# A change to a kernel

A Trainium2 kernel in raw Bass. Each change is traced through the code before it is run; then its result is given, and at the end why.

## The inputs

From the reference program:

~~~python
kernel_name = 'mk_rec_standalone_d1_rec_r8_704400'
_drawn_inputs = setup_inputs
def setup_inputs(seed: int=0):
    np.random.seed(seed)
    _w = jnp.asarray
    def _rec_inputs():
        import jax
        import jax.numpy as jnp
        _rk = jax.random.key(seed)
        r_inputs = -0.00103678 + 1.00048 * jax.random.normal(jax.random.fold_in(_rk, 1), (512, 40, 16), jnp.float32)
        return r_inputs
    r_inputs = _rec_inputs()
    def _L0_rec_setup():
        import jax, jax.numpy as jnp
        import numpy as np
        B, M, D = (256, 40, 16)
        UNITS = [100, 100, 100]
        W_SCALE = 0.05
        key = jax.random.key(seed)
        ks = jax.random.split(key, 6)
        inputs = jax.random.normal(ks[0], (B, M, D), dtype=jnp.float32)
        W0 = jax.random.normal(ks[1], (M, M, UNITS[0]), dtype=jnp.float32) * W_SCALE
        W1 = jax.random.normal(ks[2], (M, UNITS[0], UNITS[1]), dtype=jnp.float32) * W_SCALE
        W2 = jax.random.normal(ks[3], (M, UNITS[1], UNITS[2]), dtype=jnp.float32) * W_SCALE
        b0 = jnp.zeros((UNITS[0],), dtype=jnp.float32)
        b1 = jnp.zeros((UNITS[1],), dtype=jnp.float32)
        b2 = jnp.zeros((UNITS[2],), dtype=jnp.float32)
        lin_w = jax.random.normal(ks[4], (sum(UNITS), 1), dtype=jnp.float32) * W_SCALE
        lin_b = jnp.zeros((1,), dtype=jnp.float32)
        return {'inputs': inputs, 'W0': W0, 'W1': W1, 'W2': W2, 'b0': b0, 'b1': b1, 'b2': b2, 'lin_w': lin_w, 'lin_b': lin_b}
    _L0_rec_all = _L0_rec_setup()
    _L0_rec_in = {k: v for k, v in _L0_rec_all.items() if k in ('W0', 'W1', 'W2', 'b0', 'b1', 'b2', 'lin_w', 'lin_b')}
    del _L0_rec_all
    return {'r_inputs': r_inputs, 'L0_rec_W0': _L0_rec_in['W0'], 'L0_rec_W1': _L0_rec_in['W1'], 'L0_rec_W2': _L0_rec_in['W2'], 'L0_rec_b0': _L0_rec_in['b0'], 'L0_rec_b1': _L0_rec_in['b1'], 'L0_rec_b2': _L0_rec_in['b2'], 'L0_rec_lin_w': _L0_rec_in['lin_w'], 'L0_rec_lin_b': _L0_rec_in['lin_b']}
def setup_inputs(seed=0):
    import zlib
    import numpy as np
    out = dict(_drawn_inputs(seed))
    spreads = {'L0_rec_b0': (0.0, 0.1), 'L0_rec_b1': (0.0, 0.292), 'L0_rec_b2': (0.0, 0.294)}
    factors = {}
    for name, (base, spread) in spreads.items():
        noise = np.random.default_rng([zlib.crc32(name.encode()), seed]).standard_normal(out[name].shape)
        drawn = base * np.exp(spread * noise) if base else spread * noise
        out[name] = jnp.asarray(drawn.astype(out[name].dtype))
    for name, factor in factors.items():
        out[name] = (out[name] * factor).astype(out[name].dtype)
    return out
~~~

## The kernel

This version passes the check below.

~~~python
from contextlib import ExitStack
import concourse.bass as bass
from concourse import mybir
B, M, D = 512, 40, 16
H = 100
F = M + 1
J = H + 1
T = 3
C = (F // 2 + 1) // T
K = T * F
U = D // 2
N = 2 * B
NCH = U * C
SLOTS = 2 * C
GATHER_AT = 3
LAG = 8
BODY = 2 * C
GI = 5
NG = M // GI + 1
DR = 64
DW = F + 2 + 3 * (C - 1)
SEL = (1, 2, 3, 5, 6, 8)
W1_CUTS = (0, 2, 4, 6, NG)
SMALL = DR + H + 3 + 128 + T * (C - 1)
LOW_AT = 64
XS = LOW_AT + F + 1
WARM, WARM_2 = 30, 4
WQ_AT = (8, 9)
GATHER = [(side, t, i0, n) for i0, n in ((0, 32), (32, F - 32)) for t in range(T) for side in range(2)]
POOL_GATHERS = 3
VP = 4
VK = M // VP
WC_CUTS = (0, 1, 3, C)
WQ_CUTS = (0, 2, C)
def build(nc, xa, xw, w0_pairs, w1x, w2h, small, out):
    fp32, f32r = mybir.dt.float32, mybir.dt.float32r
    ALU, ACT = mybir.AluOpType, mybir.ActivationFunctionType
    with ExitStack() as ctx:
        def sb(name, shape, dt=fp32):
            return ctx.enter_context(nc.sbuf_tensor(name, shape, dt))
        def sem(name):
            return ctx.enter_context(nc.semaphore(name))
        z_high = sb("z_high", [128, SLOTS, N], f32r)
        z_low = sb("z_low", [128, SLOTS, N], f32r)
        xb_z = sb("xb_z", [128, C, N])
        x_a = sb("x_a", [128, 2, N])
        wc_high = sb("wc_high", [128, C * J], f32r)
        wc_low = sb("wc_low", [128, C * J], f32r)
        wq_high = sb("wq_high", [128, C * J], f32r)
        wq_low = sb("wq_low", [128, C * J], f32r)
        pair_sb = sb("pair_sb", [128, 2, C * J])
        w2_d = sb("w2_d", [112, F * J])
        w1_post = sb("w1_post", [112, F * J])
        v_kh = sb("v_kh", [H, M])
        small_sb = sb("small_sb", [112, SMALL])
        select_r = sb("select_r", [XS, 128 + T * (C - 1)], f32r)
        const_sb = sb("const_sb", [1, 1])
        ones = sb("ones", [J, 1])
        warm_sb = sb("warm_sb", [128, B], mybir.dt.bfloat16)
        acc = sb("acc", [J, N])
        out_sb = sb("out_sb", [1, B])
        v_sb = small_sb[0:J, 0:DR]
        lw3_rows = small_sb[0:H, DR:DR + H]
        lw3, b2 = (small_sb[0:H, DR + H + i:DR + H + i + 1] for i in range(2))
        linb = small_sb[0:1, DR + H + 2:DR + H + 3]
        select_sb = small_sb[0:XS, DR + H + 3:]
        x_split = z_high[:, SLOTS - 1, :]
        c1_sb = [w1_post[0:J, i * N:(i + 1) * N] for i in range(2)]
        prod = w1_post[0:J, 2 * N:3 * N]
        c1_ps = [ctx.enter_context(nc.psum_tensor(f"c1_ps{i}", [128, N], fp32)) for i in range(2)]
        q_ps = [ctx.enter_context(nc.psum_tensor(f"q_ps{i}", [128, N], fp32)) for i in range(2)]
        sel_ps = dict(zip(SEL, (c1_ps[1], c1_ps[0], c1_ps[1], q_ps[0], q_ps[1], q_ps[0])))
        const_ps = q_ps[0][0:1, 0:1]
        warm_ps = q_ps[1][:, 0:B]
        d_ps = [t[:, h * B:(h + 1) * B] for t in (q_ps[1], q_ps[0]) for h in range(2)]
        out_ps = c1_ps[0][0:1, 0:B]
        d_dram = nc.dram_tensor("d_dram", [DR, DW * J], fp32, kind="Internal")
        xb_loaded = [sem(f"xb_loaded{c}") for c in range(C)]
        xa_loaded = [sem(f"xa_loaded{i}") for i in range(2)]
        w0_loaded = sem("w0_loaded")
        w1_loaded = [sem(f"w1_loaded{i}") for i in range(len(W1_CUTS) - 1)]
        w2_loaded = [sem(f"w2_loaded{i}") for i in range(VP)]
        small_loaded, selected = sem("small_loaded"), sem("selected")
        d_stored = sem("d_stored")
        dpair_loaded = [sem("dpair_loaded_sp"), sem("dpair_loaded_pool")]
        out_stored = sem("out_stored")
        w2_scaled, w2_scaled_pool = sem("w2_scaled"), sem("w2_scaled_pool")
        v_summed, v_copied = sem("v_summed"), sem("v_copied")
        const_done = sem("const_done")
        const_copied = sem("const_copied")
        dgroup_done, dgroup_copied = sem("dgroup_done"), sem("dgroup_copied")
        wc_sums, wc_highs, wc_ready = sem("wc_sums"), sem("wc_highs"), sem("wc_ready")
        wq_sums, wq_highs, wq_ready = sem("wq_sums"), sem("wq_highs"), sem("wq_ready")
        filled, equals_cleared = sem("filled"), sem("equals_cleared")
        z_done, high_done, low_done = sem("z_done"), sem("high_done"), sem("low_done")
        c1_done, c1_psum_free, c1_copied = sem("c1_done"), sem("c1_psum_free"), sem("c1_copied")
        z_slots_free, q_psum_free = sem("z_slots_free"), sem("q_psum_free")
        xa_high, xa_split = sem("xa_high"), sem("xa_split")
        acc_done = sem("acc_done")
        last_q_done = sem("last_q_done")
        last_done, total_done, out_ready = sem("last_done"), sem("total_done"), sem("out_ready")
        block = ctx.enter_context(nc.Block())
        def w2_piece(i):
            return w2_d[0:H, i * VK * H:(i + 1) * VK * H].rearrange("h (k g) -> h k g", g=H)
        lw3_piece = lw3_rows.unsqueeze(1).to_broadcast([H, VK, H])
        def d_rows(row, column, n, chunks, row_step, chunk_step):
            return bass.AP(tensor=d_dram, offset=(row * DW + column) * J,
                           ap=[[row_step * J, n], [chunk_step * J, chunks], [1, J]])
        def gather_d(eng, pieces, loaded):
            eng.wait_ge(equals_cleared, 1)
            eng.wait_ge(d_stored, 16 * 4)
            for side, t, i0, n in pieces:
                p, a, b = F * t + i0, i0 - t + 2, i0 + 2
                c0 = 1 if side == 1 and t == 0 else 0
                src = d_rows(a, b, n, C, DW + 1, T) if side == 0 else d_rows(b + T * c0, a, n, C - c0, DW + 1, T * DW)
                eng.dma_start(pair_sb[p:p + n, side, c0 * J:].rearrange("p (c j) -> p c j", j=J), src
                              ).then_inc(loaded, 16)
        @block.sync
        def _(sp):
            def load_xa(u, par):
                sp.dma_start(x_a[:, par, :], xa[:, bass.ds(u * N, N)]).then_inc(xa_loaded[par], 16)
            def load_xb(u, c):
                sp.dma_start(xb_z[:, c, :], xw[T * c:T * c + 128, bass.ds(u * N, N)]).then_inc(xb_loaded[c], 16)
            def load_w0():
                sp.dma_start(pair_sb[:, :, :], w0_pairs).then_inc(w0_loaded, 16)
            def load_w2(i):
                cols = slice(i * VK * H, (i + 1) * VK * H)
                sp.dma_start(w2_d[:, cols], w2h[:, cols]).then_inc(w2_loaded[i], 16)
            def load_w1(i):
                cols = slice(W1_CUTS[i] * GI * J, min(W1_CUTS[i + 1] * GI, F) * J)
                sp.dma_start(w1_post[:, cols], w1x[:, cols]).then_inc(w1_loaded[i], 16)
            sp.dma_start(small_sb[:, :], small).then_inc(small_loaded, 16)
            for i in range(VP):
                load_w2(i)
            load_xa(0, 0)
            load_xb(0, 0)
            for i in range(len(W1_CUTS) - 1):
                load_w1(i)
            load_w0()
            def store_d(column, i, n, rows=DR):
                sp.dma_start(d_dram[0:rows, column * J:(column + n) * J], w2_d[0:rows, i * J:(i + n) * J]
                             ).then_inc(d_stored, 16)
            load_xb(0, 4)
            sp.wait_ge(dgroup_copied, 4)
            store_d(2, 0, 4 * GI)
            store_d(F + 2, 0, T * (C - 1), 48)
            load_xa(1, 1)
            sp.wait_ge(dgroup_copied, NG)
            store_d(2 + 4 * GI, 4 * GI, F - 4 * GI)
            store_d(0, F - 2, 2)
            for c in range(C):
                if c == GATHER_AT:
                    gather_d(sp, GATHER[:-POOL_GATHERS], dpair_loaded[0])
                if C + c not in SEL:
                    sp.wait_ge(low_done, c + 1)
                    load_xb(1, c)
            with sp.Fori(0, U // 2 - 1) as it:
                for par in range(2):
                    u = it * 2 + (2 + par)
                    sp.wait_ge(z_done, (it * 2 + (1 + par)) * C)
                    load_xa(u, par)
                    for c in range(C):
                        sp.wait_ge(low_done, (it * 2 + (1 + par)) * C + (c + 1))
                        load_xb(u, c)
            sp.wait_ge(out_ready, 1)
            sp.dma_start(out, out_sb[:, :]).then_inc(out_stored, 16)
            sp.wait_ge(out_stored, 16)
        @block.vector
        def _(dve):
            def scale_w2(i):
                dve.wait_ge(w2_loaded[i], 16)
                nc.vector.tensor_tensor(w2_piece(i), w2_piece(i), lw3_piece, ALU.mult).then_inc(w2_scaled, 1)
            def sum_v(i, scaled, n):
                dve.wait_ge(scaled, n)
                nc.vector.tensor_reduce(out=v_kh[:, i * VK:(i + 1) * VK], in_=w2_piece(i), op=ALU.add,
                                        axis=mybir.AxisListType.X).then_inc(v_summed, 1)
            def form(it, m):
                u, c = divmod(m, C)
                dve.wait_ge(xa_loaded[u % 2], it * 16 + 16 * (u // 2 + 1))
                if m in SEL:
                    dve.wait_ge(selected, SEL.index(m) + 1)
                    x_b = sel_ps[m][0:K, :]
                else:
                    dve.wait_ge(xb_loaded[c], it * 32 + 16 * (u + 1 - sum(k % C == c for k in SEL)))
                    x_b = xb_z[0:K, c, :]
                nc.vector.tensor_tensor(xb_z[0:K, c, :], x_a[0:K, u % 2, :], x_b, ALU.mult).then_inc(z_done, 1)
            def split(it, m):
                c = m % C
                dve.wait_ge(high_done, it * BODY + (m + 1))
                dve.wait_ge(z_slots_free, it * BODY + (m + 1))
                nc.vector.tensor_tensor(z_low[0:K, m % SLOTS, :], xb_z[0:K, c, :],
                                        z_high[0:K, m % SLOTS, :].bitcast(fp32), ALU.subtract).then_inc(low_done, 1)
            def product(it, u):
                dve.wait_ge(z_slots_free, it * BODY + (SLOTS + C * (u + 1)))
                dve.wait_ge(c1_copied, it * 2 + (u + 1))
                dve.wait_ge(acc_done, it * 2 + (u + 1))
                nc.vector.tensor_tensor(prod, q_ps[u % 2][0:J, :], c1_sb[u % 2], ALU.mult).then_inc(q_psum_free, 1)
                dve.wait_ge(q_psum_free, it * 2 + (u + 3))
                nc.vector.tensor_tensor(acc[:, :], acc[:, :], prod, ALU.add).then_inc(acc_done, 1)
            def last_product(h):
                cols = slice(h * B, (h + 1) * B)
                nc.vector.tensor_tensor(prod[:, cols], q_ps[1][0:J, cols], c1_sb[1][:, cols],
                                        ALU.mult).then_inc(last_done, 1)
            def steps(it, m0):
                for m in range(m0, m0 + BODY):
                    form(it, m)
                    if m > 0:
                        if m >= 20 and (m - 20) % C == 0:
                            product(it, (m - 20) // C)
                        split(it, m - 1)
            dve.wait_ge(small_loaded, 16)
            scale_w2(0)
            sum_v(0, w2_scaled, 1)
            scale_w2(1)
            sum_v(1, w2_scaled, 2)
            scale_w2(3)
            sum_v(2, w2_scaled_pool, 1)
            sum_v(3, w2_scaled, 3)
            steps(0, 0)
            with dve.Fori(0, NCH // BODY - 1) as it:
                steps(it, BODY)
            split(0, NCH - 1)
            product(0, U - 2)
            dve.wait_ge(acc_done, U)
            nc.vector.tensor_tensor(acc[:, 0:B], acc[:, 0:B], acc[:, B:N], ALU.add).then_inc(acc_done, 1)
            dve.wait_ge(c1_copied, U)
            dve.wait_ge(acc_done, U)
            for h in range(2):
                dve.wait_ge(last_q_done, h + 1)
                last_product(h)
        @block.scalar
        def _(act):
            def round_high(it, m):
                act.wait_ge(z_done, it * BODY + (m + 1))
                act.wait_ge(z_slots_free, it * BODY + (m + 1))
                nc.scalar.activation(z_high[0:K, m % SLOTS, :], xb_z[0:K, m % C, :], ACT.Copy).then_inc(high_done, 1)
            def copy_c1(it, u):
                act.wait_ge(c1_done, it * 2 + (u + 1))
                if u >= 1:
                    act.wait_ge(q_psum_free, it * 2 + (u + 1))
                nc.scalar.activation(c1_sb[u % 2], c1_ps[u % 2][0:J, :], ACT.Copy).then_inc(c1_copied, 1)
                act.wait_ge(c1_copied, it * 2 + (u + 1))
                act.sem_inc(c1_psum_free, 1)
            def copy_v():
                act.wait_ge(v_summed, VP)
                nc.scalar.activation(v_sb[0:H, 0:1], v_kh[:, M - 1:M], ACT.Copy)
                nc.scalar.activation(v_sb[0:H, 2:2 + M], v_kh[:, :], ACT.Copy)
                nc.scalar.activation(v_sb[0:H, F + 2:DR], v_kh[:, 0:DR - F - 2], ACT.Copy).then_inc(v_copied, 1)
            def copy_d(g):
                n = (GI if g < NG - 1 else 1) * J
                act.wait_ge(dgroup_done, g + 1)
                nc.scalar.activation(w2_d[0:DR, g * GI * J:g * GI * J + n], d_ps[g % 4][0:DR, 0:n],
                                     ACT.Copy).then_inc(dgroup_copied, 1)
            def weights_high(i, cuts, sums, high, highs):
                cols = slice(cuts[i] * J, cuts[i + 1] * J)
                act.wait_ge(sums, i + 1)
                nc.scalar.activation(high[0:K, cols], pair_sb[0:K, 0, cols], ACT.Copy).then_inc(highs, 1)
            act.wait_ge(const_done, 1)
            nc.scalar.activation(const_sb[:, :], const_ps, ACT.Identity, bias=linb,
                                 scale=float(D)).then_inc(const_copied, 1)
            nc.scalar.activation(select_r[:, :], select_sb, ACT.Copy)
            act.wait_ge(xa_loaded[0], 16)
            nc.scalar.activation(x_split[0:XS], x_a[0:XS, 0, :], ACT.Copy).then_inc(xa_high, 1)
            copy_v()
            round_high(0, 0)
            copy_d(0)
            round_high(0, 1)
            for g in range(1, 4):
                copy_d(g)
            round_high(0, 2)
            copy_d(4)
            weights_high(0, WC_CUTS, wc_sums, wc_high, wc_highs)
            copy_d(5)
            round_high(0, 3)
            copy_d(6)
            copy_d(7)
            copy_d(8)
            weights_high(1, WC_CUTS, wc_sums, wc_high, wc_highs)
            weights_high(2, WC_CUTS, wc_sums, wc_high, wc_highs)
            act.wait_ge(dgroup_copied, NG)
            for m in range(4, BODY):
                if m == SEL[-1]:
                    act.wait_ge(z_done, SEL[-1] + 1)
                    act.sem_inc(q_psum_free, 2)
                    act.sem_inc(c1_psum_free, 2)
                if m == 20 - LAG:
                    copy_c1(0, 0)
                for i in range(len(WQ_CUTS) - 1):
                    if WQ_AT[i] == m:
                        weights_high(i, WQ_CUTS, wq_sums, wq_high, wq_highs)
                round_high(0, m)
            with act.Fori(0, NCH // BODY - 1) as it:
                for m in range(BODY, 2 * BODY):
                    if (m - 20 + LAG) % C == 0:
                        copy_c1(it, (m - 20 + LAG) // C)
                    round_high(it, m)
            copy_c1(0, U - 1)
            act.wait_ge(total_done, 1)
            nc.scalar.activation(out_sb[:, :], out_ps, ACT.Identity, bias=const_sb[0:1, 0:1]).then_inc(out_ready, 1)
        @block.gpsimd
        def _(pool):
            nc.gpsimd.memset(ones[:, :], 1.0)
            nc.gpsimd.memset(warm_sb[:, :], 0.0).then_inc(filled, 1)
            nc.gpsimd.memset(acc[:, :], 0.0).then_inc(acc_done, 1)
            nc.gpsimd.sem_inc(z_slots_free, SLOTS)
            def weights(cuts, high, low, sums, highs, ready):
                for i in range(len(cuts) - 1):
                    cols = slice(cuts[i] * J, cuts[i + 1] * J)
                    nc.gpsimd.tensor_tensor(pair_sb[0:K, 0, cols], pair_sb[0:K, 0, cols], pair_sb[0:K, 1, cols],
                                            ALU.add).then_inc(sums, 1)
                    low_half(i, cuts, high, low, highs, ready)
            def low_half(i, cuts, high, low, highs, ready):
                cols = slice(cuts[i] * J, cuts[i + 1] * J)
                pool.wait_ge(highs, i + 1)
                nc.gpsimd.tensor_tensor(low[0:K, cols], pair_sb[0:K, 0, cols], high[0:K, cols].bitcast(fp32),
                                        ALU.subtract).then_inc(ready, 1)
            pool.wait_ge(small_loaded, 16)
            pool.wait_ge(w2_loaded[2], 16)
            nc.gpsimd.tensor_tensor(w2_piece(2), w2_piece(2), lw3_piece, ALU.mult).then_inc(w2_scaled_pool, 1)
            pool.wait_ge(w2_scaled_pool, 1)
            pool.wait_ge(xa_high, 1)
            nc.gpsimd.tensor_tensor(x_split[LOW_AT:XS], x_a[LOW_AT:XS, 0, :], x_split[LOW_AT:XS].bitcast(fp32),
                                    ALU.subtract).then_inc(xa_split, 1)
            pool.wait_ge(xa_split, 1)
            pool.wait_ge(w0_loaded, 16)
            weights(WC_CUTS, wc_high, wc_low, wc_sums, wc_highs, wc_ready)
            pool.wait_ge(wc_ready, len(WC_CUTS) - 1)
            nc.gpsimd.memset(pair_sb[0:F, 1, 0:J], 0.0).then_inc(equals_cleared, 1)
            gather_d(pool, GATHER[-POOL_GATHERS:], dpair_loaded[1])
            pool.wait_ge(dpair_loaded[0], 16 * (len(GATHER) - POOL_GATHERS))
            pool.wait_ge(dpair_loaded[1], 16 * POOL_GATHERS)
            weights(WQ_CUTS, wq_high, wq_low, wq_sums, wq_highs, wq_ready)
        @block.tensor
        def _(pe):
            def chunk_products(ps, high, low, m):
                c, slot = m % C, m % SLOTS
                for k, (w, z) in enumerate(((high, z_high), (low, z_high), (high, z_low))):
                    for h in range(2):
                        last = nc.tensor.matmul(ps[0:J, h * B:(h + 1) * B], w[0:K, c * J:(c + 1) * J],
                                                z[0:K, slot, h * B:(h + 1) * B],
                                                start=(c == 0 and k == 0), stop=(c == C - 1 and k == 2))
                return last
            def half(ps, high, low, m, h):
                c, slot, cols = m % C, m % SLOTS, slice(h * B, (h + 1) * B)
                for k, (w, z) in enumerate(((high, z_high), (low, z_high), (high, z_low))):
                    last = nc.tensor.matmul(ps[0:J, cols], w[0:K, c * J:(c + 1) * J], z[0:K, slot, cols],
                                            start=False, stop=(k == 2))
                return last
            def c1_chunk(it, m):
                u, c = divmod(m, C)
                if m == 0:
                    pe.wait_ge(z_done, SEL[1] + 1)
                if m in WC_CUTS[:-1]:
                    pe.wait_ge(wc_ready, WC_CUTS.index(m) + 1)
                pe.wait_ge(high_done, it * BODY + (m + 1))
                pe.wait_ge(low_done, it * BODY + (m + 1))
                if c == 0 and u >= 1:
                    pe.wait_ge(c1_psum_free, it * 2 + (u + 1))
                last = chunk_products(c1_ps[u % 2], wc_high, wc_low, m)
                if c == C - 1:
                    last.then_inc(c1_done, 1)
            def q_chunk(it, m):
                u, c = divmod(m, C)
                if m in WQ_CUTS[:-1]:
                    pe.wait_ge(wq_ready, WQ_CUTS.index(m) + 1)
                if c == 0:
                    pe.wait_ge(q_psum_free, it * 2 + (u + 1))
                chunk_products(q_ps[u % 2], wq_high, wq_low, m).then_inc(z_slots_free, 1)
            def select_xb(m):
                u, c = divmod(m, C)
                if u == 0:
                    pe.wait_ge(xa_split, 1)
                else:
                    pe.wait_ge(xa_loaded[u], 16)
                for h in range(2):
                    cols = slice(h * B, (h + 1) * B)
                    w, x = (select_r, x_split[0:XS, cols]) if u == 0 else (select_sb[0:F], x_a[0:F, u, cols])
                    last = nc.tensor.matmul(sel_ps[m][:, cols], w[:, T * c:T * c + 128], x, start=True, stop=True)
                last.then_inc(selected, 1)
            def constant():
                nc.tensor.matmul(const_ps, lw3, b2, start=True, stop=True
                                 ).then_inc(const_done, 1)
            def d_group(g):
                n = (GI if g < NG - 1 else 1) * J
                if g == 0:
                    pe.wait_ge(v_copied, 1)
                    pe.wait_ge(const_copied, 1)
                if g in W1_CUTS:
                    pe.wait_ge(w1_loaded[W1_CUTS.index(g)], 16)
                if g >= 4:
                    pe.wait_ge(dgroup_copied, g - 3)
                nc.tensor.matmul(d_ps[g % 4][0:DR, 0:n], v_sb[:, :], w1_post[0:J, g * GI * J:g * GI * J + n],
                                 start=True, stop=True).then_inc(dgroup_done, 1)
            pe.wait_ge(small_loaded, 16)
            constant()
            pe.wait_ge(filled, 1)
            for _ in range(WARM):
                nc.tensor.matmul(warm_ps, warm_sb[:, 0:128], warm_sb[:, :], start=True, stop=True)
            for _ in range(WARM_2):
                nc.tensor.matmul(warm_ps, warm_sb[:, 0:128], warm_sb[:, :], start=True, stop=True)
            select_xb(1)
            for g in range(NG):
                d_group(g)
                if g == 1:
                    select_xb(2)
                if g == 3:
                    pe.wait_ge(z_done, 2)
                    select_xb(3)
            c1_chunk(0, 0)
            pe.wait_ge(dgroup_copied, NG)
            select_xb(5)
            select_xb(6)
            for m in range(1, LAG):
                if m == 4:
                    pe.wait_ge(z_done, 6)
                    select_xb(8)
                c1_chunk(0, m)
            whole = (NCH - LAG) // BODY
            with pe.Fori(0, whole) as it:
                for m in range(LAG, LAG + BODY):
                    q_chunk(it, m - LAG)
                    c1_chunk(it, m)
            for m in range(LAG + whole * BODY, NCH):
                q_chunk(0, m - LAG)
                c1_chunk(0, m)
            for m in range(NCH - LAG, NCH - 1):
                q_chunk(0, m)
            pe.wait_ge(acc_done, U + 1)
            pe.wait_ge(c1_psum_free, U + 2)
            nc.tensor.matmul(out_ps, ones[:, :], acc[:, 0:B], start=True, stop=False)
            for h in range(2):
                half(q_ps[1], wq_high, wq_low, NCH - 1, h).then_inc(last_q_done, 1)
            for h in range(2):
                pe.wait_ge(last_done, h + 1)
                last = nc.tensor.matmul(out_ps, ones[:, :], prod[:, h * B:(h + 1) * B], start=False, stop=(h == 1))
            last.then_inc(total_done, 1)
def kernel(r_inputs, L0_rec_W0, L0_rec_W1, L0_rec_W2, L0_rec_b0, L0_rec_b1, L0_rec_b2, L0_rec_lin_w, L0_rec_lin_b):
    import numpy as np
    import concourse.bacc as bacc
    from concourse.bass_utils import run_bass_kernel_spmd
    x, w0, w1, w2, b0, b1, b2, lw, lb = (np.asarray(a) for a in (
        r_inputs, L0_rec_W0, L0_rec_W1, L0_rec_W2, L0_rec_b0, L0_rec_b1, L0_rec_b2, L0_rec_lin_w, L0_rec_lin_b))
    f = x.dtype
    xt = np.ones((F, D * B), f)
    xt[:M] = x.transpose(1, 2, 0).reshape(M, D * B)
    p = np.arange(128)
    xa = np.ascontiguousarray(xt[(p % F - p // F) % F])
    xw = np.ascontiguousarray(xt[np.arange(128 + T * (C - 1)) % F])
    full = np.zeros((F, F, J), f)
    full[:M, :M, :H] = w0
    full[M, M, :H] = b0
    full[M, M, H] = 1
    rows = np.arange(K)
    a = (rows % F - rows // F) % F
    w0_pairs = np.zeros((128, 2, C, J), f)
    for c in range(C):
        b = (rows + T * c) % F
        w0_pairs[:K, 0, c] = full[a, b]
        w0_pairs[:K, 1, c] = full[b, a]
    w0_pairs[:F, 1, 0] = 0
    w1x = np.zeros((112, F, J), f)
    w1x[:H, :M, :H] = w1.transpose(2, 0, 1)
    w1x[:H, M, H] = b1
    w1x[H, M, :H] = lw[:H, 0]
    w2h = np.zeros((112, M, H), f)
    w2h[:H] = w2.transpose(1, 0, 2)
    small = np.zeros((112, SMALL), f)
    small[:H, [1, F + 1]] = lw[H:2 * H]
    small[H, [1, F + 1]] = 1
    small[:H, DR:DR + H] = lw[2 * H:, 0]
    small[:H, DR + H] = lw[2 * H:, 0]
    small[:H, DR + H + 1] = b2
    small[0, DR + H + 2] = lb[0]
    feature = (p % F - p // F) % F
    for first, n in ((0, F), (LOW_AT, 2 * F - LOW_AT), (2 * F + 1, XS - 2 * F - 1)):
        small[first:first + n, DR + H + 3:] = feature[first:first + n, None] == np.arange(128 + T * (C - 1)) % F
    arrays = {
        "xa": xa, "xw": xw, "w0_pairs": w0_pairs.reshape(128, 2, C * J), "w1x": w1x.reshape(112, F * J),
        "w2h": w2h.reshape(112, M * H), "small": small,
    }
    nc = bacc.Bacc("TRN2", target_bir_lowering=False, num_devices=1)
    args = {n: nc.dram_tensor(n, v.shape, mybir.dt.from_np(v.dtype), kind="ExternalInput").ap()
            for n, v in arrays.items()}
    out = nc.dram_tensor("out", (1, B), mybir.dt.float32, kind="ExternalOutput").ap()
    build(nc, out=out, **args)
    r = run_bass_kernel_spmd(nc, [arrays], core_ids=[0])
    return r.results[0]["out"].reshape(B, 1)
~~~

## The check

Each version is built for the chip and then run in the instruction-level simulator with its race detector on. The run must end, and the outputs must be finite and agree with the reference within bounds. A version can fail by a data race, a semaphore race, a deadlock, NaN or inf, wrong values, a read of memory that it has not written, or a refusal by the build. The simulator fills memory that was never written with NaN and refuses most reads of bytes that still belong to an earlier tile. The race detector takes semaphore waits and drains, with what follows from them, as order. Queue order serves between TensorE's matmuls and transposes, except in the row-tile case below; on another engine it does not order a compute instruction's write after an earlier compute instruction's read, whatever the distance. It also counts as data races, when nothing orders them, two engines on one PSUM bank and 32-partition quadrant, reads included; two matmuls from different row tiles of one tiling mode into one bank and quadrant; and two Pool instructions in which different Q7 cores both read or both write the same 16 partitions, the cores being counted from each operand's start partition. A wait on an engine's compute instruction covers its earlier compute instructions. Most reads of SBUF or PSUM bytes last written under another tensor's name are refused, padding included.

## Change 1, to the kernel above

~~~diff
--- before.py
+++ after.py
@@ -25,12 +25,13 @@
 LOW_AT = 64
 XS = LOW_AT + F + 1
 WARM, WARM_2 = 30, 4
-WQ_AT = (8, 9)
+WQ_AT = (9, 10)
 GATHER = [(side, t, i0, n) for i0, n in ((0, 32), (32, F - 32)) for t in range(T) for side in range(2)]
 POOL_GATHERS = 3
 VP = 4
 VK = M // VP
 WC_CUTS = (0, 1, 3, C)
+LAST_COLUMNS = (slice(0, B), slice(B, B + B // 2), slice(B + B // 2, N))
 WQ_CUTS = (0, 2, C)
 def build(nc, xa, xw, w0_pairs, w1x, w2h, small, out):
     fp32, f32r = mybir.dt.float32, mybir.dt.float32r
@@ -197,8 +198,7 @@
                 nc.vector.tensor_tensor(prod, q_ps[u % 2][0:J, :], c1_sb[u % 2], ALU.mult).then_inc(q_psum_free, 1)
                 dve.wait_ge(q_psum_free, it * 2 + (u + 3))
                 nc.vector.tensor_tensor(acc[:, :], acc[:, :], prod, ALU.add).then_inc(acc_done, 1)
-            def last_product(h):
-                cols = slice(h * B, (h + 1) * B)
+            def last_product(cols):
                 nc.vector.tensor_tensor(prod[:, cols], q_ps[1][0:J, cols], c1_sb[1][:, cols],
                                         ALU.mult).then_inc(last_done, 1)
             def steps(it, m0):
@@ -225,9 +225,9 @@
             nc.vector.tensor_tensor(acc[:, 0:B], acc[:, 0:B], acc[:, B:N], ALU.add).then_inc(acc_done, 1)
             dve.wait_ge(c1_copied, U)
             dve.wait_ge(acc_done, U)
-            for h in range(2):
-                dve.wait_ge(last_q_done, h + 1)
-                last_product(h)
+            for i, cols in enumerate(LAST_COLUMNS):
+                dve.wait_ge(last_q_done, i + 1)
+                last_product(cols)
         @block.scalar
         def _(act):
             def round_high(it, m):
@@ -276,9 +276,10 @@
             copy_d(7)
             copy_d(8)
             weights_high(1, WC_CUTS, wc_sums, wc_high, wc_highs)
+            round_high(0, 4)
             weights_high(2, WC_CUTS, wc_sums, wc_high, wc_highs)
             act.wait_ge(dgroup_copied, NG)
-            for m in range(4, BODY):
+            for m in range(5, BODY):
                 if m == SEL[-1]:
                     act.wait_ge(z_done, SEL[-1] + 1)
                     act.sem_inc(q_psum_free, 2)
@@ -340,11 +341,11 @@
                                                 z[0:K, slot, h * B:(h + 1) * B],
                                                 start=(c == 0 and k == 0), stop=(c == C - 1 and k == 2))
                 return last
-            def half(ps, high, low, m, h):
-                c, slot, cols = m % C, m % SLOTS, slice(h * B, (h + 1) * B)
-                for k, (w, z) in enumerate(((high, z_high), (low, z_high), (high, z_low))):
-                    last = nc.tensor.matmul(ps[0:J, cols], w[0:K, c * J:(c + 1) * J], z[0:K, slot, cols],
-                                            start=False, stop=(k == 2))
+            def last_q(m, cols):
+                c, slot = m % C, m % SLOTS
+                for k, (w, z) in enumerate(((wq_high, z_high), (wq_low, z_high), (wq_high, z_low))):
+                    last = nc.tensor.matmul(q_ps[1][0:J, cols], w[0:K, c * J:(c + 1) * J], z[0:K, slot, cols],
+                                            start=False, stop=(c == C - 1 and k == 2 and cols.stop % B == 0))
                 return last
             def c1_chunk(it, m):
                 u, c = divmod(m, C)
@@ -423,16 +424,20 @@
             for m in range(LAG + whole * BODY, NCH):
                 q_chunk(0, m - LAG)
                 c1_chunk(0, m)
-            for m in range(NCH - LAG, NCH - 1):
+            for m in range(NCH - LAG, NCH - 2):
                 q_chunk(0, m)
+            last_q(NCH - 2, LAST_COLUMNS[0])
+            last_q(NCH - 1, LAST_COLUMNS[0]).then_inc(last_q_done, 1)
             pe.wait_ge(acc_done, U + 1)
             pe.wait_ge(c1_psum_free, U + 2)
             nc.tensor.matmul(out_ps, ones[:, :], acc[:, 0:B], start=True, stop=False)
-            for h in range(2):
-                half(q_ps[1], wq_high, wq_low, NCH - 1, h).then_inc(last_q_done, 1)
-            for h in range(2):
-                pe.wait_ge(last_done, h + 1)
-                last = nc.tensor.matmul(out_ps, ones[:, :], prod[:, h * B:(h + 1) * B], start=False, stop=(h == 1))
+            last_q(NCH - 2, slice(B, N))
+            last_q(NCH - 1, LAST_COLUMNS[1]).then_inc(last_q_done, 1)
+            last_q(NCH - 1, LAST_COLUMNS[2]).then_inc(last_q_done, 1)
+            for i, cols in enumerate(LAST_COLUMNS):
+                pe.wait_ge(last_done, i + 1)
+                last = nc.tensor.matmul(out_ps[:, cols.start % B:(cols.stop - 1) % B + 1], ones[:, :], prod[:, cols],
+                                        start=False, stop=(i == len(LAST_COLUMNS) - 1))
             last.then_inc(total_done, 1)
 def kernel(r_inputs, L0_rec_W0, L0_rec_W1, L0_rec_W2, L0_rec_b0, L0_rec_b1, L0_rec_b2, L0_rec_lin_w, L0_rec_lin_b):
     import numpy as np
~~~

### Trace

**1. Hunks in diff order.** Constants: C=7, K=123, U=8, N=1024, NCH=56, SLOTS=BODY=14, B=512, J=101.
- `WQ_AT` goes (8, 9) to (9, 10): ACT order of `weights_high` for wq against `round_high`.
- `LAST_COLUMNS` is new: 0:512, 512:768, 768:1024.
- `last_product(cols)` touches `prod`, `q_ps[1]`, `c1_sb[1]`, `last_done`. It now runs three times, waiting for `last_q_done` 1, 2, 3.
- ACT: `round_high(0, 4)` moves ahead of `weights_high(2, ...)`, and the loop starts at 5.
- `half` becomes `last_q`: `q_ps[1]`, chunk m, columns, with a new `stop` rule.
- PE tail: chunk 54 leaves `q_chunk`; chunks 54 and 55 go through `last_q`; three `out_ps` products replace two.

**2. WQ_AT: can ACT, Pool and PE wait in a ring?** ACT now does `round_high(0, 8)` before wq part 0, and `round_high(0, 9)` before part 1. The first needs `z_done` 9, so form(8), so `selected` 6, which `select_xb(8)` supplies at m=4 of the PE prologue, before `q_chunk(0)`. The second needs form(9) and `xb_loaded[2]`. SP issues `load_xb(1, 2)` after `low_done` 3 and before the gather at c=3. Neither depends on `wq_ready`. Pool's second wq sum follows `wq_highs` 1, given at m=9, so `wq_sums` 2 arrives for m=10. Slots 8 and 9 are below the initial 14 of `z_slots_free`. No ring.

**3. The moved `round_high(0, 4)`.** It waits for `z_done` 5. DVE reaches form(4) after split(2), which needs `high_done` 3, given by `round_high(0, 2)` earlier on ACT. Form(3) needs `selected` 3 from PE after g==3, with `z_done` 2. Form(4) needs `xb_loaded[4]` at 16, and `load_xb(0, 4)` stands before every SP wait. `weights_high(2)` waits for `wc_sums` 3, which Pool gives after `wc_highs` 2 from the earlier `weights_high(1)`. No ring here either. The wait `act.wait_ge(dgroup_copied, NG)` still stands before the `sem_inc` pair at m=8, so releasing the q_ps banks still follows ACT's copies. `round_high(0, 4)` writes only `z_high` slot 4 and touches no PSUM. Every m from 0 to 13 is still rounded once, in order.

**4. Count of `z_slots_free`.** `q_chunk` now covers 0..53, so the total is 14+54=68. The largest wait is `product(0, U - 2)`: 14+7·7=63. The last slot wait is 56. No wait needs the removed increment.

**5. Are chunks 54 and 55 accumulated correctly?** Chunk 54 has c=5, slot 12; chunk 55 has c=6, slot 13; both belong to u=7, hence `q_ps[1]`. `q_chunk(49)` has c=0 and starts both 512-column halves, after `q_psum_free` 8. Columns 0:512 receive 54 and 55. Columns 512:1024 receive 54, then 55 in two pieces of 256. Each column gets each term once, with `start=False`. `high_done` and `low_done` 56 were waited for in `c1_chunk(0, 55)`. The arithmetic is complete.

**6. The waits before `out_ps`.** `acc_done` reaches 1 (memset) + 7 products + 1 fold = 9 = U+1. `c1_psum_free` reaches 2+8=10. `product(6)` needs `z_slots_free` 63, given by chunk 48, already issued. DVE's fold does not depend on `last_q_done`. These waits are met.

**7. First piece, bank by bank.** Each PSUM tensor is 128 by 1024 fp32, 4 KiB per partition, two banks; four such tensors fill the 16 KiB. `last_q(NCH - 1, LAST_COLUMNS[0]).then_inc(last_q_done, 1)` gives 1. DVE then reads `q_ps[1]` columns 0:512, its first bank. PE meanwhile writes `out_ps` (first bank of `c1_ps[0]`) and `q_ps[1]` columns 512:1024 (second bank). The banks are disjoint, so this overlap is sound.

**8. Second piece: does the same hold?** PE issues, with nothing between:
`last_q(NCH - 1, LAST_COLUMNS[1]).then_inc(last_q_done, 1)`
`last_q(NCH - 1, LAST_COLUMNS[2]).then_inc(last_q_done, 1)`
The first completes columns 512:768, bytes 2048..3071, and sets the semaphore to 2. The second writes columns 768:1024, bytes 3072..4095. Both lie in the second 2 KiB bank of `q_ps[1]`, on partitions 0:101, all four quadrants. DVE does `dve.wait_ge(last_q_done, i + 1)` with i=1, value 2, then reads `q_ps[1][0:J, 512:768]`. Is there a wait that holds PE's three matmuls back until this read ends, or holds the read until value 3? PE's next wait is `pe.wait_ge(last_done, i + 1)`, after those matmuls are issued. DVE's wait for 3 comes only before its third product. DVE's first product does not gate it: it only ensures `last_q_done` 1 was seen. So the TensorE writes and the VectorE read of one bank and quadrant are unordered. The Trainium skill's PSUM page says such a pair collides even on disjoint columns, with no hardware arbitration; guarding must be by bank and quadrant, not by address. The check counts it as a data race.

**9. Did the old code have this overlap?** Old h=0 and h=1 were whole 512-column halves, one bank each, so DVE reading half 0 met PE in half 1's other bank. The 256-column cut is what places reader and writer together.

**10. Rest of the tail.** Output slices are 0:512, 0:256 and 256:512 of `out_ps`, matching the prod columns folded modulo 512. `stop` falls on the last product. PE reads `prod[:, cols]` after `last_done` 1, 2, 3. `last_done` and `last_q_done` each have one incrementing engine. `prod` is overwritten after `acc_done` 8 covered its reading. The middle `last_q` piece ends with `stop=False`, since 768 % 512 = 256, so DVE also reads a bank whose group is not marked stopped; that group's numbers for 512:768 are final, and the Trainium skill says the flag has no observable effect on hardware.

**11. Weighing.** The ACT moves and semaphore totals close, no deadlock appears, and sums and shapes are legal. The fault left is that `last_product(LAST_COLUMNS[1])` reads the second bank of `q_ps[1]` while `last_q(NCH - 1, LAST_COLUMNS[2])` writes it, with no ordering on any schedule. The forecast is a data race reported as a PSUM bank conflict in the tail.

Verdict before the run: it fails with a data race (chance of passing: 4 in 100).

### Result

The version failed with a data race.

~~~text
PsumBankConflict: PSUM bank conflict (core 0): DVE READ(q_ps1) and the earlier PE WRITE(q_ps1) both use PSUM bank 7, partitions 0-31, and nothing orders them: the earlier instruction is PE instruction #732 and engine DVE is only synchronized with PE instructions through #729.
Prior Instruction I-1275 :  PE Matmult out=[dt.float32@q_ps1_set+768:[[1024, 101], [1, 256]]] in=[dt.float32r@z_low_set+14080:[[14336, 123], [1, 256]], dt.float32r@wq_high_set+606:[[707, 123], [1, 101]]] start_tensor_calc=False stop_tensor_calc=True tile_size=(128, 128) tile_position=(0, 0)  update:S[last_q_done]++1
Current Instruction I-506 : DVE TensorTensor wait:S[last_q_done]>=2 out=[dt.float32@w1_post_set+2560:[[4141, 101], [1, 256]]] in=[dt.float32@q_ps1_set+512:[[1024, 101], [1, 256]], dt.float32@w1_post_set+1536:[[4141, 101], [1, 256]]] op=AluOpType.mult  update:S[last_done]++1
~~~

## Trying a fix

Step 8 found it. PE #732, the third matmul of `last_q(NCH - 1, LAST_COLUMNS[2])`, writes `q_ps1` from column 768. DVE reads from column 512 after `last_q_done>=2`, which covers PE only through #729. Both use bank 7. Chunk 55 must finish that bank before its first read.

~~~diff
--- before.py
+++ after.py
@@ -227,5 +227,5 @@
             dve.wait_ge(acc_done, U)
             for i, cols in enumerate(LAST_COLUMNS):
-                dve.wait_ge(last_q_done, i + 1)
+                dve.wait_ge(last_q_done, min(i + 1, 2))
                 last_product(cols)
         @block.scalar
@@ -433,6 +433,5 @@
             nc.tensor.matmul(out_ps, ones[:, :], acc[:, 0:B], start=True, stop=False)
             last_q(NCH - 2, slice(B, N))
-            last_q(NCH - 1, LAST_COLUMNS[1]).then_inc(last_q_done, 1)
-            last_q(NCH - 1, LAST_COLUMNS[2]).then_inc(last_q_done, 1)
+            last_q(NCH - 1, slice(B, N)).then_inc(last_q_done, 1)
             for i, cols in enumerate(LAST_COLUMNS):
                 pe.wait_ge(last_done, i + 1)
~~~

Count 2 now follows every write to bank 7, so both 256-column products read it after PE has finished there. `last_q_done` ends at 2 and DVE waits for 1, 2, 2; `last_done` still reaches 3. The remaining `out_ps` products use another bank and wait for their `prod` columns. The whole-half matmul also carries `stop`. The remaining risk is `out_ps`, whose columns 0:256 end without `stop`, or a fault elsewhere that the first one hid. Chance of passing: 89 in 100.

The patched version passed the check.

The run confirms that one whole-bank `last_q` followed by value 2 orders both 256-column products; it was not run on a chip. The patch cures the fault. It gives up the split of chunk 55's second bank and, with it, the unsafe overlap there, while the three products and the three `out_ps` slices stay. The term `cols.stop % B == 0` is now always true. The ACT moves passed with the rest, not alone.

## Why change 1 failed

By the Trainium skill's PSUM page and the check alike, two engines on one bank and quadrant need an order, whatever the columns. Before the change the cut lay on the bank edge, so the semaphore raised after each `half` covered every write to the bank then read. On a chip, an actual overlap raises `PSUM_COLLISION` and mostly gives the reader wrong data; whether this timing overlaps on silicon was not run.

The trace in hindsight. Step 8 decided it, naming the pair of accesses that the message reports. Step 7's banks and step 9's comparison with the old halves hold.

The middle piece's `stop=False` in step 10 was left untested: the failing run stopped at the bank conflict, and the patched version has no such piece. The failing run had already passed the ACT order of steps 2 and 3 without a deadlock or a report when it stopped in the tail; the patched version keeps those edits, and its pass closes them for the simulator.

To carry over. When a PSUM result is handed to another engine in smaller column pieces, check each cut against the 2 KiB bank edge (512 fp32). A semaphore raised after one piece does not protect its reader from the producer's next piece in the same bank and quadrant. Either order cures the bank conflict: the reader waits for the producer's last write to the bank, as in the patch, or the producer waits for the read before it writes its next piece.
